# Final node phase: loading the first twelve groups of x1 ahead of the aggregated sums, into a new set of SBUF buffers

A Trainium2 kernel in raw Bass, reviewed for correctness before it was run.

## The reference

~~~python
import numpy as np
import jax
import jax.numpy as jnp
def _softmax(x, axis=-1):
    return jax.nn.softmax(x, axis=axis)
def _gelu(x):
    return jax.nn.gelu(x, approximate=True)
def _silu(x):
    return jax.nn.silu(x)
def _sigmoid(x):
    return jax.nn.sigmoid(x)
def _layernorm(x, axis=-1, eps=1e-05):
    m = jnp.mean(x, axis=axis, keepdims=True)
    v = jnp.var(x, axis=axis, keepdims=True)
    return (x - m) / jnp.sqrt(v + eps)
def _scatter_add(tgt, idx, src, axis=0):
    return tgt.at[idx].add(src)
def _segment_sum(src, seg, n):
    return jax.ops.segment_sum(src, seg, n)
kernel_name = 'mk_gnn_preln_d2_gnn_r64_a2e471'
def setup_inputs(seed: int=0):
    np.random.seed(seed)
    _w = jnp.asarray
    def _rec_inputs():
        import jax
        import jax.numpy as jnp
        _gk = jax.random.key(seed)
        x = -0.0003713 + 1 * jax.random.normal(jax.random.fold_in(_gk, 1), (100000, 128), jnp.float32)
        src = jax.random.randint(jax.random.fold_in(_gk, 2), (50000,), 0, 100000, jnp.int32)
        dst = jax.random.randint(jax.random.fold_in(_gk, 3), (50000,), 0, 100000, jnp.int32)
        _o = jnp.argsort(dst, stable=True)
        src = src[_o]
        dst = dst[_o]
        edge_attr_20 = jax.random.uniform(jax.random.fold_in(_gk, 12), (50000, 20), jnp.float32, 0.0, 1)
        edge_weight = jax.random.uniform(jax.random.fold_in(_gk, 13), (50000,), jnp.float32, 0.0, 0.999998)
        return (x, src, dst, edge_attr_20, edge_weight)
    x, src, dst, edge_attr_20, edge_weight = _rec_inputs()
    def _L0_gnn_setup():
        import jax, jax.numpy as jnp
        import numpy as np
        N_NODES = 100000
        N_EDGES = 25000
        IN_DIM = 128
        HEADS = 4
        OUT_C = 32
        NEG_SLOPE = 0.2
        key = jax.random.key(seed)
        ks = jax.random.split(key, 8)
        x = jax.random.normal(ks[0], (N_NODES, IN_DIM), dtype=jnp.float32)
        s = float(np.sqrt(2.0 / (IN_DIM + HEADS * OUT_C)))
        W_l = jax.random.normal(ks[1], (IN_DIM, HEADS * OUT_C), dtype=jnp.float32) * s
        b_l = jnp.zeros((HEADS * OUT_C,), dtype=jnp.float32)
        W_r = jax.random.normal(ks[2], (IN_DIM, HEADS * OUT_C), dtype=jnp.float32) * s
        b_r = jnp.zeros((HEADS * OUT_C,), dtype=jnp.float32)
        att = jax.random.normal(ks[3], (HEADS, OUT_C), dtype=jnp.float32) * float(np.sqrt(2.0 / (HEADS + OUT_C)))
        bias = jnp.zeros((HEADS * OUT_C,), dtype=jnp.float32)
        src = jax.random.randint(ks[4], (N_EDGES,), 0, N_NODES, dtype=jnp.int64)
        dst = jax.random.randint(ks[5], (N_EDGES,), 0, N_NODES, dtype=jnp.int64)
        dst = jnp.where(dst == src, (dst + 1) % N_NODES, dst)
        return {'x': x, 'W_l': W_l, 'b_l': b_l, 'W_r': W_r, 'b_r': b_r, 'att': att, 'bias': bias, 'src': src, 'dst': dst}
    _L0_gnn_all = _L0_gnn_setup()
    _L0_gnn_in = {k: v for k, v in _L0_gnn_all.items() if k in ('W_l', 'b_l', 'W_r', 'b_r', 'att', 'bias')}
    del _L0_gnn_all
    def _L1_gnn_setup():
        import jax, jax.numpy as jnp
        import numpy as np
        LOG2 = float(np.log(2.0))
        def shifted_softplus(x):
            return jax.nn.softplus(x) - LOG2
        key = jax.random.key(seed)
        ks = jax.random.split(key, 12)
        n_atoms, n_edges = (20000, 10000)
        n_atom_basis, n_rbf, n_filters = (128, 20, 128)
        s = lambda fan_in: 1.0 / np.sqrt(fan_in)
        return {'x': jax.random.normal(ks[0], (n_atoms, n_atom_basis), jnp.float32), 'f_ij': jax.random.uniform(ks[1], (n_edges, n_rbf), jnp.float32), 'rcut_ij': jax.random.uniform(ks[2], (n_edges,), jnp.float32), 'idx_i': jnp.sort(jax.random.randint(ks[3], (n_edges,), 0, n_atoms)), 'idx_j': jax.random.randint(ks[4], (n_edges,), 0, n_atoms), 'W_in2f': jax.random.normal(ks[5], (n_atom_basis, n_filters), jnp.float32) * s(n_atom_basis), 'Wf1': jax.random.normal(ks[6], (n_rbf, n_filters), jnp.float32) * s(n_rbf), 'bf1': jnp.zeros((n_filters,), jnp.float32), 'Wf2': jax.random.normal(ks[7], (n_filters, n_filters), jnp.float32) * s(n_filters), 'bf2': jnp.zeros((n_filters,), jnp.float32), 'Wo1': jax.random.normal(ks[8], (n_filters, n_atom_basis), jnp.float32) * s(n_filters), 'bo1': jnp.zeros((n_atom_basis,), jnp.float32), 'Wo2': jax.random.normal(ks[9], (n_atom_basis, n_atom_basis), jnp.float32) * s(n_atom_basis), 'bo2': jnp.zeros((n_atom_basis,), jnp.float32)}
    _L1_gnn_all = _L1_gnn_setup()
    _L1_gnn_in = {k: v for k, v in _L1_gnn_all.items() if k in ('W_in2f', 'Wf1', 'bf1', 'Wf2', 'bf2', 'Wo1', 'bo1', 'Wo2', 'bo2')}
    del _L1_gnn_all
    return {'x': x, 'src': src, 'dst': dst, 'edge_attr_20': edge_attr_20, 'edge_weight': edge_weight, 'L0_gnn_W_l': _L0_gnn_in['W_l'], 'L0_gnn_b_l': _L0_gnn_in['b_l'], 'L0_gnn_W_r': _L0_gnn_in['W_r'], 'L0_gnn_b_r': _L0_gnn_in['b_r'], 'L0_gnn_att': _L0_gnn_in['att'], 'L0_gnn_bias': _L0_gnn_in['bias'], 'L1_gnn_W_in2f': _L1_gnn_in['W_in2f'], 'L1_gnn_Wf1': _L1_gnn_in['Wf1'], 'L1_gnn_bf1': _L1_gnn_in['bf1'], 'L1_gnn_Wf2': _L1_gnn_in['Wf2'], 'L1_gnn_bf2': _L1_gnn_in['bf2'], 'L1_gnn_Wo1': _L1_gnn_in['Wo1'], 'L1_gnn_bo1': _L1_gnn_in['bo1'], 'L1_gnn_Wo2': _L1_gnn_in['Wo2'], 'L1_gnn_bo2': _L1_gnn_in['bo2']}
def reference(x, src, dst, edge_attr_20, edge_weight, L0_gnn_W_l, L0_gnn_b_l, L0_gnn_W_r, L0_gnn_b_r, L0_gnn_att, L0_gnn_bias, L1_gnn_W_in2f, L1_gnn_Wf1, L1_gnn_bf1, L1_gnn_Wf2, L1_gnn_bf2, L1_gnn_Wo1, L1_gnn_bo1, L1_gnn_Wo2, L1_gnn_bo2):
    import jax
    import jax.numpy as jnp
    def _L0_gnn_ref(x, W_l, b_l, W_r, b_r, att, bias, src, dst):
        import jax, jax.numpy as jnp
        import numpy as np
        N_NODES = 100000
        N_EDGES = 25000
        IN_DIM = 128
        HEADS = 4
        OUT_C = 32
        NEG_SLOPE = 0.2
        N = x.shape[0]
        H, C = att.shape
        x_l = (x @ W_l + b_l).reshape(N, H, C)
        x_r = (x @ W_r + b_r).reshape(N, H, C)
        loop = jnp.arange(N, dtype=src.dtype)
        s = jnp.concatenate([src, loop])
        d = jnp.concatenate([dst, loop])
        m = x_l[s] + x_r[d]
        m = jnp.where(m >= 0, m, NEG_SLOPE * m)
        e = jnp.einsum('ehc,hc->eh', m, att)
        seg_max = jax.ops.segment_max(e, d, num_segments=N)
        e = jnp.exp(e - seg_max[d])
        denom = jax.ops.segment_sum(e, d, num_segments=N)
        alpha = e / denom[d]
        out = jax.ops.segment_sum(alpha[:, :, None] * x_l[s], d, num_segments=N)
        return out.reshape(N, H * C) + bias
    def _L1_gnn_ref(x, f_ij, rcut_ij, idx_i, idx_j, W_in2f, Wf1, bf1, Wf2, bf2, Wo1, bo1, Wo2, bo2):
        import jax, jax.numpy as jnp
        import numpy as np
        LOG2 = float(np.log(2.0))
        def shifted_softplus(x):
            return jax.nn.softplus(x) - LOG2
        n_atoms = x.shape[0]
        h = x @ W_in2f
        Wij = shifted_softplus(f_ij @ Wf1 + bf1) @ Wf2 + bf2
        Wij = Wij * rcut_ij[:, None]
        msg = h[idx_j] * Wij
        agg = jax.ops.segment_sum(msg, idx_i, num_segments=n_atoms)
        out = shifted_softplus(agg @ Wo1 + bo1) @ Wo2 + bo2
        return out
    h = jnp.maximum(_layernorm(x, axis=-1), 0.0)
    x = x + _L0_gnn_ref(h, L0_gnn_W_l, L0_gnn_b_l, L0_gnn_W_r, L0_gnn_b_r, L0_gnn_att, L0_gnn_bias, src, dst)
    h = jnp.maximum(_layernorm(x, axis=-1), 0.0)
    x = x + _L1_gnn_ref(h, edge_attr_20, edge_weight, src, dst, L1_gnn_W_in2f, L1_gnn_Wf1, L1_gnn_bf1, L1_gnn_Wf2, L1_gnn_bf2, L1_gnn_Wo1, L1_gnn_bo1, L1_gnn_Wo2, L1_gnn_bo2)
    return x
_drawn_inputs = setup_inputs
def setup_inputs(seed=0):
    import zlib
    import numpy as np
    out = dict(_drawn_inputs(seed))
    spreads = {'L0_gnn_b_l': (0.0, 0.1),
     'L0_gnn_b_r': (0.0, 0.8),
     'L0_gnn_bias': (0.0, 0.1),
     'L1_gnn_bf1': (0.0, 0.8),
     'L1_gnn_bf2': (0.0, 0.62),
     'L1_gnn_bo1': (0.0, 0.1),
     'L1_gnn_bo2': (0.0, 0.1)}
    factors = {'edge_attr_20': 3.116, 'edge_weight': 2.974}
    for name, (base, spread) in spreads.items():
        noise = np.random.default_rng([zlib.crc32(name.encode()), seed]).standard_normal(out[name].shape)
        drawn = base * np.exp(spread * noise) if base else spread * noise
        out[name] = jnp.asarray(drawn.astype(out[name].dtype))
    for name, factor in factors.items():
        out[name] = (out[name] * factor).astype(out[name].dtype)
    return out
~~~

## The kernel before

This version passed the check below.

Parts that the change does not touch are left out, as marked.

~~~python
from contextlib import ExitStack
import concourse.bass as bass
from concourse import mybir
P = 128
F = 128
HEADS = 4
HC = F // HEADS
TILES = 4
C = TILES * P
J = 16
GROUP = J * P
QUADS = J // 4
J_ACT = J - 2
RX = 4
RN = 2
EPS = 1e-5
SLOPE = 0.2
SKIP = 1 << 20
EARLY = (2, 2)
DEPTH = 24
GSEM = 4
STAGED = 6
ALU = mybir.AluOpType
ACT = mybir.ActivationFunctionType
F32 = mybir.dt.float32
BF16 = mybir.dt.bfloat16
I32 = mybir.dt.int32
def turn(k, u):
    return k + u // 2 + 1
def gnn(nc, x, src, dst, edge_attr, edge_weight, W_l, b_l, W_r, b_r, att, bias,
        W_in, Wf1, bf1, Wf2, bf2, Wo1, bo1, Wo2, bo2, out):
    N = x.shape[0]
    E = src.shape[0]
    RBF = edge_attr.shape[1]
    NC = -(-E // C)
    NC += NC % 2
    NG = -(-N // GROUP)
    FULL = E // C
    REST = E - FULL * C
    assert NG == NC // 2
    assert REST and NC == FULL + 1 and NC <= P and NC >= 6 and NG >= 4
    x1_dram = nc.dram_tensor("x1_dram", (N, F), F32).ap()
    x1_end_dram = nc.dram_tensor("x1_end_dram", (NC, P, TILES * F), F32).ap()
    sum_dram = nc.dram_tensor("sum_dram", (N + C, F), F32).ap()
    goes_dram = nc.dram_tensor("goes_dram", (NC, C), BF16).ap()
    src_dram = nc.dram_tensor("src_dram", (NC, C), F32).ap()
    keep_dram = nc.dram_tensor("keep_dram", (NC, C), BF16).ap()
    weight_dram = nc.dram_tensor("weight_dram", (NC, C), F32).ap()
    attr_dram = nc.dram_tensor("attr_dram", (NC * C, RBF), F32).ap()
    stage_dram = nc.dram_tensor("stage_dram", (STAGED, 2, P, TILES * F), F32).ap()
    with ExitStack() as ctx:
        def sb(name, shape, dt=F32):
            return ctx.enter_context(nc.sbuf_tensor(name, shape, dt))
        def two(name, shape, dt=F32):
            return [sb(f"{name}{i}", shape, dt) for i in range(2)]
        def sem(name):
            return ctx.enter_context(nc.semaphore(name))
        def sems(name, n=2):
            return [sem(f"{name}{i}") for i in range(n)]
        bank = [ctx.enter_context(nc.psum_tensor(f"bank{i}", [P, 512], F32)) for i in range(8)]
# ... lines 61 to 77 left out
        lower = sb("lower", [P, TILES * P], BF16)
        clear_rows = N + C - (NG - 1) * GROUP
        staged = [DEPTH + (2 * i + 1) * (NC - DEPTH) // (2 * STAGED) for i in range(STAGED)]
        def landed(t):
            return 128 * sum(u not in staged for u in range(t % GSEM, t + 1, GSEM))
        zero = sb("zero", [P, clear_rows])
        ones = sb("ones", [P, 1], BF16)
# ... lines 85 to 99 left out
        with ExitStack() as place:
            def at(name, shape, dt=F32):
                return place.enter_context(nc.sbuf_tensor(name, shape, dt))
# ... lines 103 to 129 left out
        with ExitStack() as place:
            def at(name, shape, dt=F32):
                return place.enter_context(nc.sbuf_tensor(name, shape, dt))
# ... lines 133 to 147 left out
            heads = at("heads", [P, F])
        with ExitStack() as place:
            def at2(name, shape, dt=F32):
                return [at(f"{name}{i}", shape, dt) for i in range(2)]
# ... lines 152 to 155 left out
            b_src = at2("b_src", [P, C])
            b_xo = at2("b_xo", [P, TILES * F])
            b_n = at("b_n", [P, TILES * F])
            b_h = at("b_h", [P, C])
            b_f = at("b_f", [P, P])
            b_abs = at("b_abs", [P, C])
            b_exp = at("b_exp", [P, C])
            b_ln = at("b_ln", [P, C])
            b_s1 = at("b_s1", [P, C])
            b_end = at2("b_end", [P, TILES])
            b_fill = at2("b_fill", [P, C])
            b_t = at("b_t", [P, C])
            b_msg = at("b_msg", [P, C])
            b_rows = at2("b_rows", [P, 3, TILES * F], BF16)
            b_rest = at("b_rest", [P, TILES * F])
            b_same = at2("b_same", [P, TILES, C], BF16)
            b_before = at("b_before", [P, TILES * P], BF16)
            b_sum = at2("b_sum", [P, TILES * F])
            b_dup = at("b_dup", [P, TILES])
            b_at = at2("b_at", [P, TILES], I32)
            b_col = at2("b_col", [P, 2 * TILES])
        with ExitStack() as place:
            f_abs_out = at2("f_abs_out", [P, 512])
            f_exp_out = at2("f_exp_out", [P, 512])
            f_ln_out = at2("f_ln_out", [P, 512])
            f_ssp_out = at2("f_ssp_out", [P, 512])
            f_sums = d_n + [at(f"f_sums{i}", [P, J * F]) for i in range(RX - RN)]
        a_xs = [sb(f"a_xs{i}", [P, TILES * F]) for i in range(DEPTH)]
        a_xd = [sb(f"a_xd{i}", [P, TILES * F]) for i in range(DEPTH)]
        load_first = sem("load_first"); load_const = sem("load_const"); pool_setup = sem("pool_setup")
        load_raw = sem("load_raw"); load_weight = sem("load_weight")
        pool_step = sem("pool_step"); sync_step = sem("sync_step")
        setup = sem("setup")
        weights_ready = sem("weights_ready")
        keep_ready = sem("keep_ready"); index_turned = sem("index_turned")
        index_ready = sem("index_ready"); store_setup = sem("store_setup"); parts = sem("parts")
        xd_loaded = sems("xd_loaded", RX); x1_stored = sems("x1_stored", RN)
        d_six = sem("d_six"); d_sumdif = sem("d_sumdif"); d_sq = sem("d_sq"); d_var = sem("d_var")
        d_log = sem("d_log"); d_rstd = sem("d_rstd"); d_shift = sem("d_shift")
        d_norm_act = sem("d_norm_act"); d_norm_dve = sem("d_norm_dve")
        d_turned = sem("d_turned"); d_relu = sem("d_relu"); d_mm = sem("d_mm"); d_x1_ready = sem("d_x1_ready")
        keep_loaded = sems("keep_loaded")
        gathered = sems("gathered", GSEM); stage_gathered = sem("stage_gathered"); stage_stored = sem("stage_stored"); stage_loaded = sem("stage_loaded")
        cleared = sem("cleared"); early_scattered = sems("early_scattered"); end_stored = sems("end_stored")
        six = sem("six"); sumdif = sem("sumdif"); sq = sem("sq"); var = sem("var")
        log_var = sem("log_var"); rstd = sem("rstd"); shift = sem("shift")
        norm_src = sem("norm_src"); norm_dst = sem("norm_dst")
        turned_src = sem("turned_src"); turned_dst = sem("turned_dst")
        h_dst = sem("h_dst")
        self_mm = sem("self_mm"); v_mm = sem("v_mm"); edge_mm = sem("edge_mm")
        self_relu = sem("self_relu"); v_copied = sem("v_copied"); edge_relu = sem("edge_relu")
        score_mm = sem("score_mm"); max_carry = sem("max_carry"); max_scan = sem("max_scan")
        dif_decay = sem("dif_decay"); dif_score = sem("dif_score")
        exp_decay = sem("exp_decay"); exp_score = sem("exp_score"); exp_self = sem("exp_self")
        decay = sem("decay"); weighted = sem("weighted"); den_scan = sem("den_scan"); sum_scan = sem("sum_scan")
        den_all = sem("den_all"); den_log = sem("den_log"); den_rec = sem("den_rec")
        att_out = sem("att_out"); out_turned = sem("out_turned")
        x1_ready = sem("x1_ready"); early_ready = sem("early_ready")
        b_x_ld = sems("b_x_ld"); b_fa_ld = sems("b_fa_ld"); b_goes_ld = sems("b_goes_ld"); b_w_ld = sems("b_w_ld")
        b_src_ld = sems("b_src_ld"); sidx_ld = sems("sidx_ld"); b_col_ld = sems("b_col_ld")
        x1_scattered = sems("x1_scattered"); added = sems("added")
        ones_set = sem("ones_set"); b_six = sem("b_six"); b_sumdif = sem("b_sumdif"); b_sq = sem("b_sq")
        b_var = sem("b_var"); b_logv = sem("b_logv"); b_rstd = sem("b_rstd"); b_shift = sem("b_shift")
        b_norm = sem("b_norm"); b_xo_ready = sem("b_xo_ready")
        b_fa_turned = sem("b_fa_turned"); b_f_ready = sem("b_f_ready"); b_z1 = sem("b_z1")
        b_abs_done = sem("b_abs_done"); b_exp_done = sem("b_exp_done"); b_ln_done = sem("b_ln_done")
        b_s1_ready = sem("b_s1_ready"); b_turned = sem("b_turned"); b_h_ready = sem("b_h_ready")
        b_hf = sem("b_hf"); b_filter = sem("b_filter"); b_masked = sem("b_masked")
        b_fill_ready = sem("b_fill_ready"); b_t_ready = sem("b_t_ready"); b_msg_ready = sem("b_msg_ready")
        b_msg_turned = sem("b_msg_turned"); b_part1 = sem("b_part1"); b_rest1 = sem("b_rest1"); b_part2 = sem("b_part2"); b_part3 = sem("b_part3"); b_same_ready = sem("b_same_ready")
        b_before_ready = sem("b_before_ready"); b_count = sem("b_count"); b_dup_ready = sem("b_dup_ready")
        b_at_ready = sem("b_at_ready"); b_summed = sem("b_summed"); b_sum_ready = sem("b_sum_ready")
        f_x1_ld = sems("f_x1_ld", RX); f_sum_ld = sems("f_sum_ld", RX); out_stored = sems("out_stored", RN)
        f_turned = sem("f_turned"); f_abs = sem("f_abs")
        f_exp = sem("f_exp"); f_ln = sem("f_ln"); f_s = sem("f_s"); f_y = sem("f_y"); f_out = sem("f_out")
        N_FIRST = 7
        N_CONST = 8
        N_RAW = 9
        in_slot = [len(range(i, NG, RN)) for i in range(RN)]
        HALF = NC // 2
        bound = N - 1
        ROUNDS = (NG - 1 - RX) // RX
        def early(s):
            return EARLY[s] * F
        def late(s):
            return 16 * (TILES - EARLY[1 - s])
        def node_rows(a, g):
            start = g * GROUP if not isinstance(g, int) or g < NG - 1 else N - GROUP
            return a[bass.ds(start, GROUP), :].rearrange("(p j) f -> p (j f)", p=P)
        block = ctx.enter_context(nc.Block())
        @block.sync
        def _(sp):
            def const(tile, a, loaded=load_const):
                sp.dma_start(tile, a).then_inc(loaded, 16)
            def load(g, slot):
                sp.dma_start(d_x[slot][:, :], node_rows(x, g)).then_inc(xd_loaded[slot], 16)
            load(0, 0)
            const(wl[:, :], W_l, load_first)
            const(wo2[:, :], Wo2, load_first)
            const(cols[:, 5:6], bo1.rearrange("(f o) -> f o", o=1), load_first)
            for n, a in enumerate((b_l, bias, bo2)):
                const(rows3[:, n * F:(n + 1) * F], a.rearrange("(a f) -> a f", a=1).broadcast_to([3, F]), load_first)
            const(bo2_all[:, :], bo2.rearrange("(a f) -> a f", a=1).broadcast_to([P, F]), load_first)
            for g in range(1, RX):
                load(g, g)
            for tile, a in ((wr, W_r), (win, W_in), (wf2, Wf2), (wo1, Wo1)):
                const(tile[:, :], a)
            const(cols[:, 0:1], att.rearrange("h (c o) -> (h c) o", o=1))
            for n, a in enumerate((b_l, b_r)):
                const(cols[:, 1 + n:2 + n], a.rearrange("(f o) -> f o", o=1))
            const(cols[:, 4:5], bf2.rearrange("(f o) -> f o", o=1))
            def store(g, slot):
                sp.wait_ge(d_x1_ready, QUADS * g + QUADS)
                sp.dma_start(node_rows(x1_dram, g), d_x1[slot % RN][:, :]).then_inc(x1_stored[slot % RN], 16)
            with sp.Fori(0, ROUNDS) as m:
                for i in range(RX):
                    store(m * RX + i, i)
                    load(m * RX + i + RX, i)
            for g in range(ROUNDS * RX, NG):
                if g == NG - 1:
                    sp.wait_ge(x1_stored[(g - 1) % RN], 16 * in_slot[(g - 1) % RN])
                store(g, g % RX)
                if g + RX < NG:
                    load(g + RX, g % RX)
            sp.wait_ge(store_setup, 96)
            sp.wait_ge(index_ready, 3)
            sum_flat = sum_dram.rearrange("n f -> (n f)")
            def clear(k):
                if isinstance(k, int) and k == NG - 1:
                    sp.dma_start(sum_flat[k * GROUP * F:(N + C) * F].rearrange("(p m) -> p m", p=P), zero[:, :]).then_inc(cleared, 16)
                else:
                    sp.dma_start(sum_flat[bass.ds(k * GROUP * F, GROUP * F)].rearrange("(p m) -> p m", p=P),
                                 zero[:, 0:J * F]).then_inc(cleared, 16)
            def step_a(t):
# ... lines 290 to 295 left out
                if 3 <= t < NC + 3:
                    sp.wait_ge(x1_ready, t - 2)
                    sp.sem_inc(sync_step, 1)
                    sp.dma_start(x1_end_dram[t - 3:t - 2, :, :].rearrange("o p f -> (o p) f"),
                                 a_x1[1 - s][:, :]).then_inc(end_stored[1 - s], 16)
                if t % 2 and t < NC:
                    clear(t // 2)
                if t + DEPTH - 4 in staged:
# ... lines 304 to 308 left out
                    for sent in (norm_src, norm_dst, x1_ready):
                        sp.wait_ge(sent, g - DEPTH + 1)
                        sp.sem_inc(sync_step, 1)
                    sp.dma_start(a_xs[g % DEPTH][:, :], stage_dram[i, 0, :, :]).then_inc(stage_loaded, 16)
                    sp.dma_start(a_xd[g % DEPTH][:, :], stage_dram[i, 1, :, :]).then_inc(stage_loaded, 16)
            for i in range(RN):
                sp.wait_ge(x1_stored[i], 16 * in_slot[i])
# ... lines 316 to 349 left out
                    sp.wait_ge(b_msg_ready, t - 1)
                    sp.sem_inc(sync_step, 1)
                sp.dma_start(b_goes[s][:, :], goes_dram[bass.ds(NC - 1 - t, 1), :].broadcast_to([P, C])).then_inc(b_goes_ld[s], 16)
                sp.dma_start(b_w[s][:, :], weight_dram[bass.ds(NC - 1 - t, 1), :].broadcast_to([P, C])).then_inc(b_w_ld[s], 16)
                if t0 >= 2:
                    sp.wait_ge(b_at_ready, t - 1)
                    sp.sem_inc(sync_step, 1)
                sp.dma_start(b_src[s][:, :], src_dram[bass.ds(NC - 1 - t, 1), :].broadcast_to([P, C])).then_inc(b_src_ld[s], 16)
                sp.dma_start(b_col[s][:, :], columns[:, bass.ds(8 * (NC - 1 - t), 8)]).then_inc(b_col_ld[s], 16)
            load_rows_b(0, 0, 0)
            for u in range(4):
                step_b(0, u, u)
            with sp.Fori(2, HALF - 1) as k:
                for u in range(2):
                    step_b(k, u, 4 + u)
            step_b(HALF - 1, 0, 4)
            step_b(HALF - 1, 1, 5, ahead=False)
            for s in range(2):
                sp.wait_ge(x1_scattered[s], late(s) * HALF)
            def load_sums(g, slot):
                sp.dma_start(f_sums[slot][:, :], node_rows(sum_dram, g)).then_inc(f_sum_ld[slot], 16)
            def load_x1(g, slot):
                sp.dma_start(d_x[slot][:, :], node_rows(x1_dram, g)).then_inc(f_x1_ld[slot], 16)
            def step_f(g, slot, more=True):
                if more or g + RX < NG:
                    sp.wait_ge(f_turned, QUADS * g + QUADS)
                    load_sums(g + RX, slot)
                if more or g + RX - 1 < NG:
                    load_x1(g + RX - 1, (slot - 1) % RX)
                sp.wait_ge(f_out, QUADS * g + QUADS)
                sp.dma_start(node_rows(out, g), d_x1[slot % RN][:, :]).then_inc(out_stored[slot % RN], 16)
            load_x1(0, 0)
            for s in range(2):
                sp.wait_ge(added[s], 64 * HALF)
            for g in range(RX):
                load_sums(g, g)
                if 0 < g < RX - 1:
                    load_x1(g, g)
            with sp.Fori(0, ROUNDS) as m:
                for i in range(RX):
                    step_f(m * RX + i, i)
            for g in range(ROUNDS * RX, NG):
                if g == NG - 1:
                    sp.wait_ge(out_stored[(g - 1) % RN], 16 * in_slot[(g - 1) % RN])
                step_f(g, g % RX, more=False)
            for i in range(RN):
                sp.wait_ge(out_stored[i], 16 * in_slot[i])
        @block.gpsimd
        def _(pool):
            pool.memset(ident[:, :], 0.0)
            pool.memset(ones3[:, :], 1.0)
            pool.memset(raw[:, 0, :], 0)
            pool.memset(raw[:, 1, :], SKIP)
            pool.memset(raw[:, 2:4, :], -1)
            pool.memset(weight_f[:, :], 0.0).then_inc(pool_setup, 1)
            pool.wait_ge(pool_setup, 1)
            pool.affine_select(out=ident[:, :], in_=ident[:, :], compare_op=ALU.not_equal, fill=1.0, base=0,
                               pattern=[[-1, P]], channel_multiplier=1).then_inc(pool_setup, 1)
            def by_chunk(i, r0, r1, a):
                pool.dma_start(raw[r0:r1, i, :], a.rearrange("(r c) -> r c", c=C)).then_inc(load_raw, 16)
            def part(i, r, c0, a):
                pool.dma_start(raw[r:r + 1, i, c0:c0 + a.shape[0]], a.rearrange("(o c) -> o c", o=1)).then_inc(load_raw, 16)
            by_chunk(0, 0, FULL, src[0:FULL * C])
            part(0, FULL, 0, src[FULL * C:E])
            by_chunk(1, 0, FULL, dst[0:FULL * C])
            part(1, FULL, 0, dst[FULL * C:E])
# ... lines 416 to 450 left out
            def gather_src(t, h):
                if h == 0:
# ... lines 453 to 455 left out
                    if t >= DEPTH:
                        pool.wait_ge(norm_src, t - DEPTH + 1)
                        pool.sem_inc(pool_step, 1)
                for j in (2 * h, 2 * h + 1):
                    pool.indirect_dma_start(a_xs[t % DEPTH][:, j * F:(j + 1) * F], None, x, column(t, j)).then_inc(gathered[t % GSEM], 16)
            def gather_dst(t, h):
                if h == 0 and t >= DEPTH:
                    pool.wait_ge(norm_dst, t - DEPTH + 1)
                    pool.sem_inc(pool_step, 1)
                    pool.wait_ge(x1_ready, t - DEPTH + 1)
                    pool.sem_inc(pool_step, 1)
                for j in (2 * h, 2 * h + 1):
                    pool.indirect_dma_start(a_xd[t % DEPTH][:, j * F:(j + 1) * F], None, x, column(t, TILES + j)).then_inc(gathered[t % GSEM], 16)
            def early_scatters(t):
                s = t % 2
# ... lines 471 to 475 left out
            def gather_stage(i, h):
# ... lines 477 to 479 left out
                for j in (2 * h, 2 * h + 1):
                    for rows, n in ((a_xs, 0), (a_xd, TILES)):
                        pool.indirect_dma_start(rows[DEPTH - 1][:, j * F:(j + 1) * F], None, x, column(staged[i], n + j)).then_inc(stage_gathered, 16)
                if h:
                    pool.wait_ge(stage_gathered, 128 * (i + 1))
                    pool.sem_inc(pool_step, 1)
                    for n, rows in enumerate((a_xs, a_xd)):
                        pool.dma_start(stage_dram[i, n, :, :], rows[DEPTH - 1][:, :]).then_inc(stage_stored, 16)
            ahead = [(gather_stage, i, h) for i in range(STAGED) for h in range(2)]
            ahead += [(gather, t, h) for t in range(DEPTH) for gather in (gather_src, gather_dst) for h in range(2)]
# ... lines 490 to 503 left out
            for t in range(NC):
# ... lines 505 to 508 left out
                done = max(done, until)
            pool.wait_ge(cleared, 16 * NG)
            def scatters(k, u):
                s = u % 2
# ... lines 513 to 519 left out
            def adds(k, u, first=False):
# ... lines 521 to 526 left out
                for j in range(TILES):
                    pool.indirect_dma_start(sum_dram, bass.IndirectOffsetOnAxis(ap=b_at[s][:, j:j + 1], axis=0),
                                            b_sum[s][:, j * F:(j + 1) * F], None, compute_op=ALU.add).then_inc(added[s], 16)
            for u in range(4):
                scatters(0, u)
# ... lines 532 to 539 left out
        def statistics(dve, st, n, six_done, sumdif_done, sq_done, var_done, at, count):
# ... lines 541 to 547 left out
            dve.wait_ge(sq_done, count)
            dve.tensor_tensor(st["var"][:, 0:n], st["sq"][:, 0:n], st["sq2"][:, 0:n], ALU.add).then_inc(var_done, 1)
        def inverse_deviation(act, st, n, var_done, log_done, rstd_done, count):
            act.wait_ge(var_done, count)
# ... lines 552 to 558 left out
        ONE = slice(0, 1)
        @block.vector
        def _(dve):
# ... lines 562 to 589 left out
            def edge_lists():
# ... lines 591 to 596 left out
                dve.scalar_tensor_tensor(out=scatter_f[:, :], in0=goes_f[:, :], scalar=float(SKIP), in1=rawf[:, 1, :],
                                         op0=ALU.mult, op1=ALU.add).then_inc(keep_ready, 1)
                dve.tensor_copy(goes_b[:, :], goes_f[:, :]).then_inc(keep_ready, 1)
            def edge_weights():
# ... lines 601 to 610 left out
                dve.tensor_scalar(att_lin[:, :], heads[:, :], cols[:, 0:1], SLOPE, ALU.mult, ALU.mult)
                dve.tensor_tensor(cols[:, 3:4], cols[:, 1:2], cols[:, 2:3], ALU.add).then_inc(weights_ready, 1)
            def index_columns():
                dve.wait_ge(index_turned, 4)
# ... lines 615 to 637 left out
            def x1_d(g, slot, m, q):
                dve.wait_ge(d_mm, QUADS * g + q + 1)
                if q == 0 and not (isinstance(g, int) and g < RN):
                    dve.wait_ge(x1_stored[slot % RN], 16 * (RX // RN * m + slot // RN))
                dve.tensor_tensor(d_x1[slot % RN][:, q * 512:(q + 1) * 512], bank[2 + q % 2][:, :],
                                  d_x[slot][:, q * 512:(q + 1) * 512], ALU.add).then_inc(d_x1_ready, 1)
            def statistics_d(g, slot):
                if not (isinstance(g, int) and g < 2):
# ... lines 646 to 703 left out
            def step_a(t):
# ... lines 705 to 725 left out
                if back:
                    dve.wait_ge(out_turned, t - 1)
                    if t >= 4:
                        dve.wait_ge(end_stored[s], 16 * ((t - 4) // 2 + 1))
                    dve.tensor_tensor(a_x1[s][:, :], bank[6 + s][:, :], a_xd[(t - 2) % DEPTH][:, :], ALU.add).then_inc(x1_ready, 1)
                if t + 2 < NC:
                    sums_a(t + 2)
                if back:
                    dve.wait_ge(x1_ready, t - 1)
                    if t >= 4:
                        dve.wait_ge(early_scattered[s], 16 * EARLY[s] * ((t - 4) // 2 + 1))
                    dve.tensor_tensor(a_xo[s][:, 0:early(s)], a_x1[s][:, 0:early(s)], bo_row[:, 0:early(s)], ALU.add).then_inc(early_ready, 1)
                if paired:
                    statistics(dve, stat_e[pair % 2], 4 * TILES, six, sumdif, sq, var, pair, pair + 1)
# ... lines 740 to 745 left out
                if mid:
                    dve.wait_ge(exp_score, t)
                    dve.wait_ge(decay, t)
                    dve.tensor_tensor_scan(a_den[o][:, :], a_dec[:, :], a_p[:, :], 0.0 if t == 1 else a_den[s][:, C - 1:C],
                                           ALU.mult, ALU.add).then_inc(den_scan, 1)
                    dve.tensor_tensor(a_pv[:, :], a_p[:, :], a_v[o][:, :], ALU.mult).then_inc(weighted, 1)
                    dve.wait_ge(den_scan, t)
                    dve.wait_ge(exp_self, t)
                    dve.tensor_tensor(a_all[:, :], a_den[o][:, :], a_ps[:, :], ALU.add).then_inc(den_all, 1)
                    dve.wait_ge(weighted, t)
                    dve.tensor_tensor_scan(a_sum[o][:, :], a_dec[:, :], a_pv[:, :], 0.0 if t == 1 else a_sum[s][:, C - 1:C],
                                           ALU.mult, ALU.add).then_inc(sum_scan, 1)
                    dve.wait_ge(den_rec, t)
                    dve.wait_ge(sum_scan, t)
# ... lines 760 to 776 left out
            def sums_b(k, u, t0):
# ... lines 778 to 783 left out
                if t0 >= 2:
                    dve.wait_ge(x1_scattered[s], late(s) * turn(k, u - 2))
                dve.tensor_tensor(b_xo[s][:, early(1 - s):], b_x[s][:, early(1 - s):], bo_row[:, early(1 - s):], ALU.add).then_inc(b_xo_ready, 1)
            def mask_b(k, u):
                s = u % 2
# ... lines 789 to 795 left out
            def step_b(k, u, t0, ahead=True, front=True, mid=True, back=True):
# ... lines 797 to 799 left out
                if mid:
                    dve.wait_ge(b_hf, t)
                    dve.wait_ge(b_goes_ld[o], 16 * turn(k, u - 1))
                    dve.tensor_tensor_scan(b_fill[o][:, ::-1], b_goes[o][:, ::-1], bank[3][:, ::-1],
                                           0.0 if t0 == 1 else b_fill[s][:, 0:1], ALU.mult, ALU.add).then_inc(b_fill_ready, 1)
                    dve.wait_ge(b_filter, t)
                    dve.wait_ge(b_w_ld[o], 16 * turn(k, u - 1))
                    dve.scalar_tensor_tensor(out=b_t[:, :], in0=bank[4][:, :], scalar=cols[:, 4:5], in1=b_w[o][:, :],
                                             op0=ALU.add, op1=ALU.mult).then_inc(b_t_ready, 1)
                    dve.wait_ge(b_fill_ready, t)
                    dve.wait_ge(b_t_ready, t)
# ... lines 811 to 815 left out
                if front:
                    dve.wait_ge(b_ln_done, t + 1)
                    dve.scalar_tensor_tensor(out=b_s1[:, :], in0=bank[1][:, :], scalar=0.0, in1=b_ln[:, :],
                                             op0=ALU.max, op1=ALU.add).then_inc(b_s1_ready, 1)
                if mid:
                    dve.wait_ge(b_part1, t)
# ... lines 822 to 824 left out
                if back:
# ... lines 826 to 829 left out
                    if t0 >= 4:
                        dve.wait_ge(added[s], 64 * turn(k, u - 4))
                    dve.tensor_tensor(b_at[s][:, :], b_dup[:, :], b_col[s][:, 0:TILES], ALU.add).then_inc(b_at_ready, 1)
                if mid:
                    dve.wait_ge(b_src_ld[o], 16 * turn(k, u - 1))
# ... lines 835 to 840 left out
                    dve.wait_ge(b_part2, t)
                    dve.tensor_tensor(b_rows[o][:, 2, :], b_rest[:, :], b_rows[o][:, 1, :], ALU.subtract).then_inc(b_part3, 1)
                    dve.wait_ge(b_same_ready, t)
                    if t0 >= 2:
                        dve.wait_ge(b_count, t - 1)
                    own = b_same[o][:, :, :]
                    own = bass.AP(tensor=own.tensor, offset=own.offset, ap=[list(own.ap[0]), [C + P, TILES], [1, P]])
                    dve.tensor_tensor(b_before[:, :].rearrange("p (j c) -> p j c", j=TILES), own,
                                      lower[:, :].rearrange("p (j c) -> p j c", j=TILES), ALU.mult).then_inc(b_before_ready, 1)
            sums_b(0, 0, 0)
            mask_b(0, 0)
            for u in range(4):
                step_b(0, u, u, mid=u >= 1, back=u >= 2)
            with dve.Fori(2, HALF - 1) as k:
                for u in range(2):
                    step_b(k, u, 4 + u)
            step_b(HALF - 1, 0, 4)
            step_b(HALF - 1, 1, 5, ahead=False)
            step_b(HALF, 0, 4, ahead=False, front=False)
            step_b(HALF, 1, 5, ahead=False, front=False, mid=False)
            def f_ssp(c, q, c0):
                dve.wait_ge(f_ln, c + 1)
                if c0 >= 2:
                    dve.wait_ge(f_y, c - 1)
                dve.scalar_tensor_tensor(out=f_ssp_out[q % 2][:, :], in0=bank[q][:, :], scalar=cols[:, 6:7],
                                         in1=f_ln_out[q % 2][:, :], op0=ALU.max, op1=ALU.add).then_inc(f_s, 1)
            def f_rows(c, q, slot, m, c0):
                dve.wait_ge(f_y, c + 1)
                if q == 0:
                    dve.wait_ge(f_x1_ld[slot], 16 * (m + 1))
                    if c0 >= QUADS * RN:
                        dve.wait_ge(out_stored[slot % RN], 16 * (RX // RN * m + slot // RN))
                dve.tensor_tensor(d_x1[slot % RN][:, q * 512:(q + 1) * 512], bank[4 + q][:, :],
                                  d_x[slot][:, q * 512:(q + 1) * 512], ALU.add).then_inc(f_out, 1)
            def f_group(g, slot, m, g0):
                for q in range(QUADS):
                    f_ssp(QUADS * g + q, q, QUADS * g0 + q)
                    if q >= 2:
                        f_rows(QUADS * g + q - 2, q - 2, slot, m, QUADS * g0 + q - 2)
                    elif g0:
                        f_rows(QUADS * g + q - 2, QUADS + q - 2, (slot - 1) % RX, m if slot else m - 1, QUADS * g0 + q - 2)
            for g in range(RX):
                f_group(g, g, 0, g)
            with dve.Fori(1, 1 + ROUNDS) as m:
                for i in range(RX):
                    f_group(m * RX + i, i, m, RX)
            for g in range((1 + ROUNDS) * RX, NG):
                f_group(g, g % RX, g // RX, g)
            for n in (2, 1):
                f_rows(QUADS * NG - n, QUADS - n, (NG - 1) % RX, (NG - 1) // RX, QUADS * NG - n)
        @block.scalar
        def _(act):
            act.preload_act_table_set("natural_log_exp_and_others")
            def step_d(g, slot, front=True, back=True, ahead=True):
                if front:
                    act.wait_ge(d_shift, g + 1)
                    if not (isinstance(g, int) and g < RN):
                        act.wait_ge(d_turned, QUADS * (g - 1))
                for q in range(QUADS):
                    if back:
                        c = QUADS * (g - 1) + q
                        act.wait_ge(d_turned, c + 1)
                        if not (isinstance(c, int) and c < 2):
                            act.wait_ge(d_mm, c - 1)
                        act.activation(turned[q % 2][:, :], bank[q % 2][:, :], ACT.Relu).then_inc(d_relu, 1)
                    if front:
                        for j in range(4 * q, min(4 * q + 4, J_ACT)):
                            last = act.activation(d_n[slot % RN][:, j * F:(j + 1) * F], d_x[slot][:, j * F:(j + 1) * F], ACT.Relu,
                                                  scale=stat_d[slot % 2]["rstd"][:, j:j + 1], bias=stat_d[slot % 2]["shift"][:, j:j + 1])
                        last.then_inc(d_norm_act, 1)
                if ahead:
                    if not (isinstance(g, int) and g < 1):
                        act.wait_ge(d_norm_dve, g)
                    inverse_deviation(act, stat_d[(slot + 1) % 2], J, d_var, d_log, d_rstd, g + 2)
            inverse_deviation(act, stat_d[0], J, d_var, d_log, d_rstd, 1)
            for g in range(RX):
                step_d(g, g, back=g > 0)
            with act.Fori(1, 1 + ROUNDS) as m:
                for i in range(RX):
                    step_d(m * RX + i, i)
            for g in range((1 + ROUNDS) * RX, NG + 1):
                step_d(g, g % RX, front=g < NG, ahead=g < NG - 1)
            def norm_tile(to, rows, st, n, j):
                return act.activation(to[:, j * F:(j + 1) * F], rows[:, j * F:(j + 1) * F], ACT.Relu,
                                      scale=st["rstd"][:, n:n + 1], bias=st["shift"][:, n:n + 1])
            def norms_dst(t):
                if t >= 1:
                    act.wait_ge(turned_dst, t)
                for j in range(TILES):
                    last = norm_tile(a_nd, a_xd[t % DEPTH], stat_e[t // 2 % 2], t % 2 * 2 * TILES + TILES + j, j)
                last.then_inc(norm_dst, 1)
            def norms_src(t):
# ... lines 933 to 935 left out
                for j in range(TILES):
                    last = norm_tile(a_ns, a_xs[t % DEPTH], stat_e[t // 2 % 2], t % 2 * 2 * TILES + j, j)
                last.then_inc(norm_src, 1)
            def step_a(t):
# ... lines 940 to 1051 left out
            def f_abs_of(c, q):
                act.wait_ge(f_turned, c + 1)
                act.activation(f_abs_out[q % 2][:, :], bank[q][:, :], ACT.Abs, bias=cols[:, 5:6]).then_inc(f_abs, 1)
            def f_network(c, q, c0, ahead=True):
                act.wait_ge(f_abs, c + 1)
                act.activation(f_exp_out[q % 2][:, :], f_abs_out[q % 2][:, :], ACT.Exp, scale=-1.0).then_inc(f_exp, 1)
# ... lines 1058 to 1072 left out
        def _(pe):
# ... lines 1074 to 1089 left out
            def d_turn(g, slot, q):
# ... lines 1091 to 1094 left out
                if not (isinstance(c, int) and c < 2):
                    pe.wait_ge(d_relu, c - 1)
                turn_tiles(bank[q % 2], d_n[slot % RN][:, q * 512:(q + 1) * 512]).then_inc(d_turned, 1)
            def d_multiply(g, q):
                c = QUADS * g + q
# ... lines 1100 to 1235 left out
            step_b(HALF, 1, 5, front=False, mid=False)
            def f_turn(c, q, slot, m, c0):
                if q == 0:
                    pe.wait_ge(f_sum_ld[slot], 16 * (m + 1))
                if c0 >= 4:
                    pe.wait_ge(f_s, c - 3)
                turn_tiles(bank[q], f_sums[slot][:, q * 512:(q + 1) * 512]).then_inc(f_turned, 1)
            def f_second(c, q, c0):
                if c0 >= 4:
                    pe.wait_ge(f_out, c - 3)
                pe.wait_ge(f_s, c + 1)
                for j in range(TILES):
                    last = pe.matmul(bank[4 + q][:, j * F:(j + 1) * F], f_ssp_out[q % 2][:, j * P:(j + 1) * P], wo2[:, :],
                                     start=True, stop=True)
                last.then_inc(f_y, 1)
            def f_group(g, slot, m, g0):
                for q in range(QUADS):
                    c, c0 = QUADS * g + q, QUADS * g0 + q
# ... lines 1254 to 1266 left out
_INS = ['x', 'src', 'dst', 'edge_attr_20', 'edge_weight', 'L0_gnn_W_l', 'L0_gnn_b_l', 'L0_gnn_W_r', 'L0_gnn_b_r',
        'L0_gnn_att', 'L0_gnn_bias', 'L1_gnn_W_in2f', 'L1_gnn_Wf1', 'L1_gnn_bf1', 'L1_gnn_Wf2', 'L1_gnn_bf2',
        'L1_gnn_Wo1', 'L1_gnn_bo1', 'L1_gnn_Wo2', 'L1_gnn_bo2']
def kernel(**inputs):
# ... lines 1271 to 1276 left out
    for name in _INS:
        a = _np.ascontiguousarray(inputs[name])
        arrays[f"in_{name}"] = a
        args.append(nc.dram_tensor(f"in_{name}", a.shape, _mybir.dt.from_np(a.dtype), kind="ExternalInput").ap())
    out = nc.dram_tensor("out", inputs['x'].shape, _mybir.dt.float32, kind="ExternalOutput").ap()
# ... lines 1282 to 1285 left out
~~~

## The change

The last phase adds the output network's result to x1, group by group, and it used to fetch only group 0 of x1 before the scatter-adds had finished. This version loads the first `PRE = 12` groups as soon as all x1 rows have been scattered, so these transfers overlap the tail of the edge phase. They go into `f_pre`, which takes the address range of the gather rings `a_xs` and `a_xd`, idle since layer one. The four `f_x1_ld` semaphores each count a batch of three early groups and then continue with the ordinary ring in `d_x`.

~~~diff
--- before.py
+++ after.py
@@ -15,8 +15,9 @@
 RN = 2
 EPS = 1e-5
 SLOPE = 0.2
 SKIP = 1 << 20
+PRE = 12
 EARLY = (2, 2)
 DEPTH = 24
 GSEM = 4
 STAGED = 6
@@ -179,8 +180,10 @@
             f_exp_out = at2("f_exp_out", [P, 512])
             f_ln_out = at2("f_ln_out", [P, 512])
             f_ssp_out = at2("f_ssp_out", [P, 512])
             f_sums = d_n + [at(f"f_sums{i}", [P, J * F]) for i in range(RX - RN)]
+        with ExitStack() as place:
+            f_pre = [place.enter_context(nc.sbuf_tensor(f"f_pre{i}", [P, J * F], F32)) for i in range(PRE)]
         a_xs = [sb(f"a_xs{i}", [P, TILES * F]) for i in range(DEPTH)]
         a_xd = [sb(f"a_xd{i}", [P, TILES * F]) for i in range(DEPTH)]
         load_first = sem("load_first"); load_const = sem("load_const"); pool_setup = sem("pool_setup")
         load_raw = sem("load_raw"); load_weight = sem("load_weight")
@@ -234,8 +237,10 @@
         in_slot = [len(range(i, NG, RN)) for i in range(RN)]
         HALF = NC // 2
         bound = N - 1
         ROUNDS = (NG - 1 - RX) // RX
+        BATCH = PRE // RX
+        assert PRE % RX == 0 and PRE + RX < ROUNDS * RX and PRE * J <= DEPTH * 2 * TILES
         def early(s):
             return EARLY[s] * F
         def late(s):
             return 16 * (TILES - EARLY[1 - s])
@@ -373,20 +378,21 @@
             def step_f(g, slot, more=True):
                 if more or g + RX < NG:
                     sp.wait_ge(f_turned, QUADS * g + QUADS)
                     load_sums(g + RX, slot)
-                if more or g + RX - 1 < NG:
+                if not isinstance(g, int) or PRE <= g + RX - 1 < NG:
                     load_x1(g + RX - 1, (slot - 1) % RX)
                 sp.wait_ge(f_out, QUADS * g + QUADS)
                 sp.dma_start(node_rows(out, g), d_x1[slot % RN][:, :]).then_inc(out_stored[slot % RN], 16)
-            load_x1(0, 0)
+            for g in range(PRE):
+                sp.dma_start(f_pre[g][:, :], node_rows(x1_dram, g)).then_inc(f_x1_ld[g // BATCH], 16)
             for s in range(2):
                 sp.wait_ge(added[s], 64 * HALF)
             for g in range(RX):
                 load_sums(g, g)
-                if 0 < g < RX - 1:
-                    load_x1(g, g)
-            with sp.Fori(0, ROUNDS) as m:
+            for g in range(PRE):
+                step_f(g, g % RX)
+            with sp.Fori(PRE // RX, ROUNDS) as m:
                 for i in range(RX):
                     step_f(m * RX + i, i)
             for g in range(ROUNDS * RX, NG):
                 if g == NG - 1:
@@ -864,25 +870,30 @@
                     dve.wait_ge(f_y, c - 1)
                 dve.scalar_tensor_tensor(out=f_ssp_out[q % 2][:, :], in0=bank[q][:, :], scalar=cols[:, 6:7],
                                          in1=f_ln_out[q % 2][:, :], op0=ALU.max, op1=ALU.add).then_inc(f_s, 1)
             def f_rows(c, q, slot, m, c0):
+                rows = d_x[slot]
                 dve.wait_ge(f_y, c + 1)
-                if q == 0:
-                    dve.wait_ge(f_x1_ld[slot], 16 * (m + 1))
-                    if c0 >= QUADS * RN:
-                        dve.wait_ge(out_stored[slot % RN], 16 * (RX // RN * m + slot // RN))
+                if isinstance(c, int) and c < QUADS * PRE:
+                    rows = f_pre[c // QUADS]
+                    if c % (QUADS * BATCH) == 0:
+                        dve.wait_ge(f_x1_ld[c // (QUADS * BATCH)], 16 * BATCH)
+                elif q == 0:
+                    dve.wait_ge(f_x1_ld[slot], 16 * BATCH + 16 * (m + 1 - PRE // RX))
+                if q == 0 and c0 >= QUADS * RN:
+                    dve.wait_ge(out_stored[slot % RN], 16 * (RX // RN * m + slot // RN))
                 dve.tensor_tensor(d_x1[slot % RN][:, q * 512:(q + 1) * 512], bank[4 + q][:, :],
-                                  d_x[slot][:, q * 512:(q + 1) * 512], ALU.add).then_inc(f_out, 1)
+                                  rows[:, q * 512:(q + 1) * 512], ALU.add).then_inc(f_out, 1)
             def f_group(g, slot, m, g0):
                 for q in range(QUADS):
                     f_ssp(QUADS * g + q, q, QUADS * g0 + q)
                     if q >= 2:
                         f_rows(QUADS * g + q - 2, q - 2, slot, m, QUADS * g0 + q - 2)
                     elif g0:
                         f_rows(QUADS * g + q - 2, QUADS + q - 2, (slot - 1) % RX, m if slot else m - 1, QUADS * g0 + q - 2)
-            for g in range(RX):
-                f_group(g, g, 0, g)
-            with dve.Fori(1, 1 + ROUNDS) as m:
+            for g in range(PRE + RX):
+                f_group(g, g % RX, g // RX, g)
+            with dve.Fori(1 + PRE // RX, 1 + ROUNDS) as m:
                 for i in range(RX):
                     f_group(m * RX + i, i, m, RX)
             for g in range((1 + ROUNDS) * RX, NG):
                 f_group(g, g % RX, g // RX, g)
~~~

## The check

The check is the build for the chip, then a run in the instruction-level simulator with its race detector on. The run must end, and the outputs must be finite and agree with the reference within bounds. The ways it can end:

A. it passes
B. a data race: two accesses to the same memory (SBUF, PSUM or DRAM) that nothing orders, a PSUM bank conflict among them
C. a semaphore race: a wait that different increments can meet, or an increment or clear that is not ordered with a wait and can change what the wait sees
D. deadlock or hang: instructions wait on each other for ever, whether the build finds the cycle, the simulator stops, or the run times out
E. NaN or inf turns up in an output or on the way
F. wrong values: finite, but they differ from the reference by more than the check allows
G. a read of memory that was never written or still holds another tile's data, or an access out of bounds
H. the build refuses the kernel: no space, an operand or instruction that the hardware rules do not allow, or a check of the builder such as low-precision accumulation
I. the chip stops the program with an error

## The review, before the run

Sizes: NC = 98, HALF = NG = 49, ROUNDS = 11, BATCH = 3. The new assert holds: 12 % 4 = 0, 16 < 44, 192 <= 192.

**Semaphore counts.** Each `f_x1_ld[i]` gets 3 × 16 = 48 from the early loads. The vector engine waits for `16 * BATCH` at c = 0, 12, 24 and 36, which are q = 0 of groups 0, 3, 6 and 9. The first ring load on semaphore 0 is group 12, issued in `step_f(9)`. By then sync has waited for `f_out` of group 8, so the wait for 48 has passed. Semaphores 1 to 3 behave the same with groups 13 to 15. Group 12 waits for 48 + 16 × (3 + 1 − 3) = 64, which is right. Safe.

**Ring loads.** `PRE <= g + RX - 1 < NG` starts at g = 9 with group 12 in slot 0. The Fori from 3 to 10 continues with group 15 in slot 3, and the tail ends with group 48. No group is missed or loaded twice. Each slot is reloaded only after `f_out` of its last group. Safe.

**Vector loop.** Groups 0 to 15 are unrolled, 16 to 47 are in the Fori, and 48 is last. The carried rows of group 11 (c = 46, 47) pick `f_pre[11]`. Those of group 15 inside the Fori pick `d_x[3]`. The `out_stored` wait keeps its count, 2m + slot // 2. Safe.

**DRAM.** The early loads follow `sp.wait_ge(x1_scattered[s], late(s) * HALF)`, as the old `load_x1(0, 0)` did. Safe.

**SBUF addresses.** This place deserves the least trust. `f_pre` gets its own `with ExitStack() as place:`, opened after the blocks of `b_*` and `f_*` have closed. Nothing permanent is allocated between the b block, the f block and `a_xs`. All of them therefore start at the same free address. `f_pre` does cover `a_xs`/`a_xd` (12 × 8 KiB = 96 KiB), but the b and f buffers lie in that range too.

- The f block comes to 32 KiB: `f_abs_out`, `f_exp_out`, `f_ln_out` and `f_ssp_out` at 4 KiB each, plus two `f_sums` of 8 KiB. In allocation order `f_pre[0]` lies on `f_abs_out` and `f_exp_out`, `f_pre[1]` on `f_ln_out` and `f_ssp_out`, and `f_pre[2]` and `f_pre[3]` on `f_sums[2]` and `f_sums[3]`.
- The b buffers shown add up to about 50 KiB, so they lie wholly inside the 96 KiB.

A different placement can hardly rescue this. `f_pre` (96), `d_x` (32), `d_n` (16), `d_x1` (16) and the f block (32) are live together, 192 KiB in all. `zero` adds 8.6 KiB and `lower` 1 KiB, before weights, `bo_row` and index columns. The Trainium skill's SBUF page gives about 208 KiB usable.

**What orders the overlap.** The twelve loads are issued before `sp.wait_ge(added[s], 64 * HALF)`. At that point sync knows only that the x1 scatters have ended. The last chunks of the edge phase still use `b_same`, `b_rows` and `b_before`. Pool's accumulating DMAs still read `b_sum[s]` and `b_at[s]`, and their completion is exactly what `added` counts. The `f_pre` writes are unordered with all of these.

The final phase collides as well. `load_sums(2, 2)` writes the bytes of `f_pre[2]` with no wait for the earlier load; the skill's DMA page says a shared queue does not order two DMAs. The scalar engine writes `f_abs_out` after `f_turned`, which is unordered with the vector read of `f_pre[0]` in `f_rows`.

The old code avoided this: its early load went to `d_x[0]`, which lies outside these blocks. With the race detector on, the first report should be an `f_pre` load against a live b buffer. On a chip, the sums and the first output groups could be wrong.

**Numerics and build.** The arithmetic and dtypes are unchanged. `f_pre` needs no more space than `a_xs` and `a_xd` after it.

Chances: A 7%, B 82%, C 1%, D 1%, E 1%, F 5%, G 2%, H 1%, I 0%.

Forecast: B

## The result

The version failed with a data race.

~~~text
RaceCondition: Single-core race (core 0)
WRITE(f_pre0) without proper synchronization with prior op WRITE(b_goes1) that updates b_goes_ld1 to 784, but this WRITE only waited on b_goes_ld1 >= 768. Both are SDMA packets (numbered per (queue, engine) ring, over the whole run, in the order their producers registered them): prior is packets on HWDGE queue of SP (qSPDynamicHW) engines 0,1,2,3,4,5,6,7,8,9,10,11,12,13,14,15 (#1150 on engine 0); current is packets on HWDGE queue of SP (qSPDynamicHW) engines 0,1,2,3,4,5,6,7,8,9,10,11,12,13,14,15 (#1154 on engine 0): same ring (engine 0), but no packet from #1150 up to (not including) #1154 car [cut]
Prior Instruction I-1119 :  SP DMACopy out=[dt.bfloat16@b_goes1_set:[[512, 128], [1, 512]]] in=[dt.bfloat16@goes_dram_set:[[0, 128], [1, 512]]] queue=qSPDynamicHW mode=Copy oob_is_err=True cce_op=AluOpType.bypass single_packet=False ant_dge_precooked=True  update:S[b_goes_ld1]+=16
Current Instruction I-1127 :  SP DMACopy wait:S[x1_scattered1]>=1568 out=[dt.float32@f_pre0_set:[[2048, 128], [1, 2048]]] in=[dt.float32@x1_dram_set:[[2048, 128], [1, 2048]]] queue=qSPDynamicHW mode=Copy oob_is_err=True cce_op=AluOpType.bypass single_packet=False ant_dge_precooked=True  update:S[f_x1_ld0]+=16
~~~

## The repair

A later version passed the same check. Against the failing version:

~~~diff
--- before.py
+++ after.py
@@ -10,19 +10,19 @@
 J = 16
 GROUP = J * P
 QUADS = J // 4
 J_ACT = J - 2
 RX = 4
 RN = 2
 EPS = 1e-5
 SLOPE = 0.2
 SKIP = 1 << 20
-PRE = 12
+PRE = 8
 EARLY = (2, 2)
 DEPTH = 24
 GSEM = 4
 STAGED = 6
 ALU = mybir.AluOpType
 ACT = mybir.ActivationFunctionType
 F32 = mybir.dt.float32
 BF16 = mybir.dt.bfloat16
 I32 = mybir.dt.int32
@@ -175,22 +175,23 @@
             b_dup = at("b_dup", [P, TILES])
             b_at = at2("b_at", [P, TILES], I32)
             b_col = at2("b_col", [P, 2 * TILES])
         with ExitStack() as place:
             f_abs_out = at2("f_abs_out", [P, 512])
             f_exp_out = at2("f_exp_out", [P, 512])
             f_ln_out = at2("f_ln_out", [P, 512])
             f_ssp_out = at2("f_ssp_out", [P, 512])
             f_sums = d_n + [at(f"f_sums{i}", [P, J * F]) for i in range(RX - RN)]
+        a_xs = [sb(f"a_xs{i}", [P, TILES * F]) for i in range(DEPTH)]
+        a_xd = [sb(f"a_xd{i}", [P, TILES * F]) for i in range(DEPTH - 4 * (PRE - RX))]
         with ExitStack() as place:
-            f_pre = [place.enter_context(nc.sbuf_tensor(f"f_pre{i}", [P, J * F], F32)) for i in range(PRE)]
-        a_xs = [sb(f"a_xs{i}", [P, TILES * F]) for i in range(DEPTH)]
-        a_xd = [sb(f"a_xd{i}", [P, TILES * F]) for i in range(DEPTH)]
+            f_pre = [place.enter_context(nc.sbuf_tensor(f"f_pre{i}", [P, J * F], F32)) for i in range(PRE - RX)] + d_x
+        a_xd += [sb(f"a_xd{i}", [P, TILES * F]) for i in range(len(a_xd), DEPTH)]
         load_first = sem("load_first"); load_const = sem("load_const"); pool_setup = sem("pool_setup")
         load_raw = sem("load_raw"); load_weight = sem("load_weight")
         pool_step = sem("pool_step"); sync_step = sem("sync_step")
         setup = sem("setup")
         weights_ready = sem("weights_ready")
         keep_ready = sem("keep_ready"); index_turned = sem("index_turned")
         index_ready = sem("index_ready"); store_setup = sem("store_setup"); parts = sem("parts")
         xd_loaded = sems("xd_loaded", RX); x1_stored = sems("x1_stored", RN)
         d_six = sem("d_six"); d_sumdif = sem("d_sumdif"); d_sq = sem("d_sq"); d_var = sem("d_var")
@@ -233,19 +234,19 @@
         f_exp = sem("f_exp"); f_ln = sem("f_ln"); f_s = sem("f_s"); f_y = sem("f_y"); f_out = sem("f_out")
         N_FIRST = 7
         N_CONST = 8
         N_RAW = 9
         in_slot = [len(range(i, NG, RN)) for i in range(RN)]
         HALF = NC // 2
         bound = N - 1
         ROUNDS = (NG - 1 - RX) // RX
         BATCH = PRE // RX
-        assert PRE % RX == 0 and PRE + RX < ROUNDS * RX and PRE * J <= DEPTH * 2 * TILES
+        assert J == 4 * TILES and PRE % RX == 0 and PRE + RX < ROUNDS * RX
         def early(s):
             return EARLY[s] * F
         def late(s):
             return 16 * (TILES - EARLY[1 - s])
         def node_rows(a, g):
             start = g * GROUP if not isinstance(g, int) or g < NG - 1 else N - GROUP
             return a[bass.ds(start, GROUP), :].rearrange("(p j) f -> p (j f)", p=P)
         block = ctx.enter_context(nc.Block())
         @block.sync
~~~

## Which parts matter

Each of these was run through the same check:

- only the part of the repair at lines 19 to 19 (from `PRE = 12`) of the failing version: failed with a data race, as before
- only the part of the repair at lines 184 to 187 (from `with ExitStack() as place:`) of the failing version: was refused by the build ("AssertionError: ran out of SBUF while allocating tensor f_pre6 (dt.float32[128, 2048]); need 8192B, have 6432B (base=222912, top=229344) /   line 1294, in kernel: gnn(nc, *args, out) /   line 187, in gnn: f_pre = [place.enter_context(nc.sbuf_tensor(f"f_pre{i}", [P, J * F], F32)) for i in range(PRE - RX)] + d_x")
- only the part of the repair at lines 242 to 242 (from `assert PRE % RX == 0 and PRE + RX < ROUNDS * RX and PRE * J <= DEPTH *`) of the failing version: failed with a data race, as before
- the repair without its part at lines 19 to 19 (from `PRE = 12`) of the failing version: was refused by the build ("AssertionError: ran out of SBUF while allocating tensor f_pre6 (dt.float32[128, 2048]); need 8192B, have 6432B (base=222912, top=229344) /   line 1294, in kernel: gnn(nc, *args, out) /   line 187, in gnn: f_pre = [place.enter_context(nc.sbuf_tensor(f"f_pre{i}", [P, J * F], F32)) for i in range(PRE - RX)] + d_x")
- the repair without its part at lines 184 to 187 (from `with ExitStack() as place:`) of the failing version: failed with a data race, as before
- the repair without its part at lines 242 to 242 (from `assert PRE % RX == 0 and PRE + RX < ROUNDS * RX and PRE * J <= DEPTH *`) of the failing version: passed the check

## Why

`f_pre` is allocated over memory that the edge phase still uses. `with ExitStack() as place:` opens after the `b_*` and `f_*` blocks have been closed, and nothing permanent is allocated between them. All three blocks and `a_xs` therefore begin at the same address. The refused build gives that address. `f_pre6` was to go at 222912, after 24 `a_xs` buffers of 2048 B and six `f_pre` buffers of 8192 B, so the shared area starts at 124608. With `PRE = 12`, `f_pre` covers the first 96 KiB from there. The printed `b_*` buffers take about 50 KiB of that.

The message follows from the sync program. In its last edge step, `step_b(HALF - 1, 1, 5, ahead=False)`, sync loads `b_goes[1]`, `b_w[1]`, `b_src[1]` and `b_col[1]`. There are 98 chunks, so 49 of them use slot 1, and this `b_goes[1]` load raises `b_goes_ld1` to 16 × 49 = 784.

Next come the two waits on `x1_scattered`, the second for 32 × 49 = 1568, and then the first `f_pre` load. The ring numbers agree: #1150 is `b_goes1`, and #1154 is the fourth DMA after it.

No wait of sync implies 784. `sp.wait_ge(b_msg_ready, t - 1)` in that step covers the chunk before in slot 1, whose fill scan had waited for 16 × 48 = 768. That agrees with the `>= 768` in the message. The x1 scatters do not depend on this last `b_goes[1]` load.

The vector engine waits for 784 and reads `b_goes[1]` in `step_b(HALF, 0, 4, ahead=False, front=False)`, and sync never waits for that read before the `f_pre` load. So the x1 rows may land before the row of `goes`, and before its reader and the other live `b_*` buffers are finished.

The cure is at lines 184 to 187. `a_xs` (48 KiB) and the first eight `a_xd` buffers (16 KiB) are now allocated first. The temporary `f_pre` buffers follow, and the last sixteen `a_xd` buffers (32 KiB) reuse exactly their 32 KiB. The f block (32 KiB) thus lies within the first 64 KiB, and so, as the pass suggests, does the b block, which is not printed in full. The four dedicated `f_pre` buffers lie beyond it, on `a_xd[8]` to `a_xd[23]`.

The other four entries of `f_pre` are `d_x`; the old code already wrote group 0 into `d_x[0]` at this point. Each `d_x` slot is refilled by the ring only after `f_out` of the early group it held: group 8 goes into `d_x[0]` in `step_f(5)`, after `step_f(4)` has waited for group 4. Different bytes make this a real cure, not a silenced check.

`PRE = 8` alone still races, because 64 KiB from the shared base still overlaps the b block. It is needed for space. With `PRE = 12` the new layout asks for eight dedicated buffers, and the build stops at `f_pre6`. The repair without the new layout races as before. The changed assert has no part in it: alone it races, and the repair without it passes.

The check reported only one pair. That the other overlaps, such as `f_pre[2]` with `f_sums[2]`, would be reported too is read from the code, not run. The declaration of `b_goes` is among the lines left out; its overlap with `f_pre0` rests on the message.

## On a chip

It can do harm on a chip as well: the x1 loads write over edge-phase buffers that may still be in use, so masks, messages or sums can come out wrong. This rests on the code and on the Trainium skill's page "DMA: Bandwidth & Descriptors", which says that two DMAs on one queue may finish their writes out of order; no chip run is shown.

## The review in hindsight

The review named the cause and the letter. The deciding step was following the allocator instead of the names: "All of them therefore start at the same free address." It then asked what sync knows when it issues the loads, and answered that "sync knows only that the x1 scatters have ended".

It listed `b_same`, `b_rows`, `b_before`, `b_sum` and `b_at` as the live partners. The reported one was `b_goes1`, one of sync's own row loads, which may still be in flight when the first `f_pre` load is issued. The four `sp.dma_start` lines at the end of sync's edge step, with no wait for their completion in sync, show it.

One loose point is the support for "A different placement can hardly rescue this." It took about 208 KiB as usable, as the skill's SBUF page does; the builder's top is the address 229344. For twelve separate buffers the conclusion stands: their 96 KiB and the 32 KiB of the f block exceed the 102 KiB from 124608 to that top. The count did not consider holding some of the groups in `d_x` itself. Twelve groups failed to fit in the layout tried even so, but eight, four of them held in `d_x`, fit and passed.

## What to carry to other kernels

When a buffer is placed over memory said to be idle, work out its address range from the order in which the allocation scopes open and close, and list every buffer that shares it, not only the one it was meant to replace. When a load is moved earlier, ask for each of those buffers which wait of the issuing engine proves its last write and last read done. That includes the engine's own earlier DMAs, since a shared queue does not order their writes.
